# A change to a kernel

A Trainium2 kernel in raw Bass. Each change is traced through the code before it is run; then its result is given, and at the end why.

## The inputs

From the reference program:

~~~python
kernel_name = 'mk_gps_d1_gnn_r32_6d92fe'
~~~

The reference program's inputs, by name, type and shape:

~~~text
x: float32 [625, 1024]
src: int32 [10000]
dst: int32 [10000]
L0_gnn_W: float32 [4, 1024, 256]
L0_gnn_a_l: float32 [4, 256]
L0_gnn_a_r: float32 [4, 256]
L0_mix_w_qkv: float32 [1024, 3072]
L0_mix_w_o: float32 [1024, 1024]
L0_ffn_weight: float32 [1024, 1024]
L0_ffn_bias: float32 [1024]
~~~

## The kernel

This version passes the check below. Parts that the changes do not touch are left out, as marked.

~~~python
import concourse.bass as bass
from concourse import mybir
# ... lines 3 to 9 stand in the diff
    N, D = x.shape
    P = 125
    NT = N // P
    KT = D // 128
    HEADS, F = 4, 256
    CH = 512
    DK, PAIR = 64, 128
    NPAIR = D // PAIR
    HP = NPAIR // 2
    E = edges.shape[1]
    ET = E // P
    SEG = ET // NT
    QUAD = 4
    HALF = (N + 1) // 2 + 1
    NPAD = 2 * ((N + 1) // 2)
    BASE = 4096
    GROUP_SEGS = [(0, 1), (2, 3), (4,)]
    NG = len(GROUP_SEGS)
    assert max(len(g) for g in GROUP_SEGS) * SEG * P < BASE and NT * P == N and ET * P == E
    MAGIC = 12582912.0
# ... lines 30 to 32 left out
    Z_CH, KV_CH, Q_CH = 2, 4, 2
    RQ = (Z_CH + KV_CH) * KT
    UPS = 2 * NT
    NU = D // CH * KT
    ctx = ExitStack()
    with ctx:
# ... lines 39 to 45 stand in the diff
        def sb(name, shape, dtype=f32):
            return ctx.enter_context(nc.sbuf_tensor(name, shape, dtype))
        x_sb = at("x_sb", [P, NT, D], f32, 0)
        act_hi = at("act_hi", [128, KT, N], f32r, 20480)
        act_lo = at("act_lo", [128, KT, N], f32r, 40480)
        z_hi = at("z_hi", [P, NT, D], f32r, AREA)
# ... lines 52 to 59 stand in the diff
        dst_f = at("dst_f", [P, ET], f32, AREA + 57984)
        src_half = at("src_half", [P, ET], f32, AREA + 58304)
        src_worth = at("src_worth", [P, ET], f32, AREA + 58624)
        wo_hi = at("wo_hi", [128, KT, D], f32r, AREA)
        wo_lo = at("wo_lo", [128, KT, D], f32r, AREA + 32768)
# ... lines 65 to 76 stand in the diff
        exp_a = at("exp_a", [P, N], f32, GAT + 5024)
        exp_b = at("exp_b", [P, N], f32, GAT + 7552)
        prob = at("prob", [P, 2, N], f32, GAT + 10080)
        pt_hi = at("pt_hi", [P, NT, P], f32r, GAT + 15104)
# ... lines 81 to 96 stand in the diff
        bn = sb("bn", [P, 2, 6])
        mv = sb("mv", [P, NT, 2])
        ln = sb("ln", [P, NT, 9])
        elr = sb("elr", [P, NT, 2 * HEADS])
# ... lines 101 to 106 left out
        abs_sum = sb("abs_sum", [128, NU + 1])
        scales = sb("scales", [128, 8])
        ps = ctx.enter_context(nc.psum_tensor("ps", [128, 8, 512], f32))
        pt_ps = ps[:, 5:7, :].rearrange("p b (c q) -> p (b c) q", q=128)
        AGG = 7
# ... lines 112 to 117 stand in the diff
        consts = sem("consts")
        kv_zero = sem("kv_zero")
        idx = sem("idx")
        oh_ready, oh_used = sem("oh_ready"), sem("oh_used")
# ... lines 122 to 129 stand in the diff
        proj_done = sem("proj_done")
        z_hi_ready, z_used = sem("z_hi_ready"), sem("z_used")
        el = sem("el")
        el_ps, el_free = sem("el_ps"), sem("el_free")
# ... lines 134 to 137 left out
        agg_done, agg_free = sem("agg_done"), sem("agg_free")
        rs = sem("rs")
        kq_copy, kq_min, kq_exp, kq_ready = sem("kq_copy"), sem("kq_min"), sem("kq_exp"), sem("kq_ready")
        ones_v, kv_done, kv_free = sem("ones_v"), sem("kv_done"), sem("kv_free")
        qt_done, qt_free = sem("qt_done"), sem("qt_free")
        f_abs, fscale, fs_ps = sem("f_abs"), sem("fscale"), sem("fs_ps")
# ... lines 144 to 156 stand in the diff
        def unit(u):
            return u // NT, u % NT
        def stream_q(i):
            return RQ + i if i < QUAD else RQ + QUAD + 2 * (i - QUAD) + 1
        def stream_o(i):
            return RQ + QUAD + 2 * i if i < NU - QUAD else RQ + NU + i
        NSTREAM = RQ + 2 * NU
        EARLY = RQ + QUAD
        block = ctx.enter_context(nc.Block())
        @block.sync
        def _(sp):
            sp.dma_start(edge_i[:], edges.rearrange("a (p t) -> p a t", p=P)).then_inc(edges_in, 16)
            for t in range(NT):
                sp.dma_start(x_sb[:, t, :], x[t * P:(t + 1) * P, :]).then_inc(x_in[t], 16)
                if t < QUAD:
                    sp.dma_start(w_raw[:, t, :], weights[t]).then_inc(raw_in[t], 16)
            sp.dma_start(alr[:], bass.AP(a_lr.tensor, 0, [[0, P], [1, 2 * D]])).then_inc(alr_in, 16)
            def load_quad(q):
                for s in range(QUAD):
# ... lines 176 to 207 stand in the diff
                    sp.dma_start(out[t * P:(t + 1) * P, c * CH:(c + 1) * CH],
                                 x_sb[:, t, c * CH:(c + 1) * CH]).then_inc(stored, 16)
            sp.wait_ge(stored, 16 * 2 * NT)
        @block.gpsimd
        def _(pool):
# ... lines 213 to 215 left out
            pool.memset(ones[:], 1.0).then_inc(consts, 1)
            pool.memset(ident[:], 0.0).then_inc(consts, 1)
            pool.wait_ge(consts, 4)
# ... lines 219 to 229 stand in the diff
                                   w_hi[:, i % QUAD, :].bitcast(f32), ALU.subtract).then_inc(w_ready, 1)
            def lo_o(i):
                c, k = i // KT, i % KT
                pool.wait_ge(w_hi_ready, stream_o(i) + 1)
                pool.tensor_tensor(wo_lo[:, k, c * CH:(c + 1) * CH], w_raw[:, stream_o(i) % QUAD, :],
                                   wo_hi[:, k, c * CH:(c + 1) * CH].bitcast(f32),
                                   ALU.subtract).then_inc(w_ready, 1)
            for i in range(NU):
                lo_o(i)
                if i + QUAD < NU:
# ... lines 240 to 272 stand in the diff
                if k < KT - 1:
                    act.wait_ge(w_used, ci * (KT - 1) + (k + 1))
                else:
# ... lines 276 to 298 stand in the diff
                act.wait_ge(pr, un * 2 + 1)
                act.activation(exp_a[:], score[:, b, :], ACT.Exp, bias=sm[:, u, 2:3]).then_inc(exps, 1)
# ... lines 301 to 309 stand in the diff
                            act.activation(el_rows[:, a, :].rearrange("p (c q) -> p c q", q=P),
                                           pt_ps[:P, 0:NT, :P], ACT.Copy).then_inc(el_free, 1)
                        exps_of(0, j * UPS)
                    if g in UNIT_STEPS:
                        u = UNIT_STEPS.index(g)
                        act.wait_ge(pt_done, j * UPS + (u + 1))
                        act.wait_ge(agg_done, j * UPS + (u + 1))
# ... lines 317 to 372 stand in the diff
                    act.activation(act_hi[:, 4 * b:4 * b + 4, t * P:(t + 1) * P],
                                   ps[:, 4 + b, :].rearrange("p (c q) -> p c q", q=128)[:, :, :P],
                                   ACT.Copy).then_inc(attn_hi, 1)
# ... lines 376 to 381 stand in the diff
                c = ln[:, t, :]
                dve.reciprocal(c[:, 2:3], c[:, 1:2]).then_inc(signal, 1)
                dve.wait_ge(signal, n + 1)
                dve.tensor_tensor(c[:, 3:4], c[:, 2:3], c[:, 2:3], ALU.mult).then_inc(signal, 1)
                dve.wait_ge(signal, n + 2)
                dve.tensor_tensor(c[:, 4:5], c[:, 3:4], c[:, 0:1], ALU.mult).then_inc(signal, 1)
                dve.wait_ge(signal, n + 3)
                dve.tensor_scalar(c[:, 5:6], c[:, 4:5], -0.5, 1.5, ALU.mult, ALU.add).then_inc(signal, 1)
                dve.wait_ge(signal, n + 4)
                dve.tensor_tensor(c[:, 6:7], c[:, 5:6], c[:, 2:3], ALU.mult).then_inc(signal, 1)
                dve.wait_ge(signal, n + 5)
# ... lines 393 to 396 left out
            dve.wait_ge(idx, 3)
            dve.tensor_copy(src_half[:], half_i[:, 0, :]).then_inc(idx, 1)
# ... lines 399 to 442 stand in the diff
                pk, un, cs = packed[:, g, :, :], unpack[:], csum[:]
                dve.tensor_scalar(un, pk, -BASE / 2.0 + 48.0, 1.0 / BASE, ALU.add, ALU.mult).then_inc(up, 1)
# ... lines 445 to 473 left out
            with dve.Fori(0, Z_CH) as c:
                for nt in range(NT):
                    for a in range(2):
                        for side in range(2):
# ... lines 478 to 480 left out
                            dve.scalar_tensor_tensor(
                                out=junk[:], in0=tmp[:, nt, a * F:(a + 1) * F], scalar=1.0,
                                in1=alr[:, side, ds(c * CH + a * F, F)], op0=ALU.mult, op1=ALU.mult,
                                accum_out=elr[:, nt, ds(c * 2 + (side * HEADS + a), 1)]).then_inc(el, 1)
                    dve.wait_ge(el, (c * NT + nt) * ELS + (ELS + 1))
                    dve.wait_ge(z_hi_ready, c * NT + (nt + 1))
# ... lines 487 to 503 stand in the diff
                er = sm[:, u, 5:6]
                s0 = un * 6
                dve.tensor_scalar(er, elr[:, dt, ds(j * 2 + (HEADS + a), 1)], 0.0, None, ALU.add).then_inc(st, 1)
# ... lines 507 to 544 left out
            with dve.Fori(0, 2) as j:
# ... lines 546 to 564 left out
                for b in range(2):
                    dve.wait_ge(kv_done, j * 2 + (b + 2))
                    dve.wait_ge(kv_zero, 1)
                    for h in range(2):
                        rws = slice(h * DK, (h + 1) * DK)
                        src = ps[rws, 5 + b, :2 * (PAIR + 1)].rearrange("p (r f) -> p r f", f=PAIR + 1)
# ... lines 571 to 595 stand in the diff
                    dve.wait_ge(num_done, 3 * t + b + 1)
                    src = ps[:P, 5 + b, :n * (PAIR + 2)].rearrange("p (r f) -> p r f", f=PAIR + 2)
                    dve.tensor_scalar(den[:, t % 2, 6 * b:6 * b + 2 * n].rearrange("p (r h) -> p r h", h=2),
                                      src[:, :, PAIR:PAIR + 2], DEN_EPS, None, ALU.add).then_inc(at_v, 1)
# ... lines 600 to 617 left out
            def second_ln(t):
# ... lines 619 to 624 left out
                for h in range(2):
                    dve.bn_stats(bn[:, h, :], x_sb[:, t, h * CH:(h + 1) * CH]).then_inc(x1, 1)
                dve.wait_ge(x1, n + 4)
                dve.bn_aggr(mv[:, t, :], bn[:].rearrange("p a b -> p (a b)")).then_inc(x1, 1)
# ... lines 629 to 636 stand in the diff
            dve.wait_ge(kq_ready, 5 * NT)
            attention(0)
            attn_split(0)
            for t in range(NT):
# ... lines 641 to 648 stand in the diff
            dve.wait_ge(gm_ps, 1)
            dve.reduce_max(gmax[:], ps[0:1, 4, :P], axis=AX.X).then_inc(gm, 1)
            dve.wait_ge(gm_ps, 2)
            dve.tensor_scalar(scales[:P, 3:4], ps[:P, 5, 0:1], 1.0 / 127.0, None, ALU.mult).then_inc(gm, 1)
            dve.wait_ge(gm, 3)
            dve.reciprocal(scales[:P, 4:5], scales[:P, 3:4]).then_inc(quant, 1)
            dve.scalar_tensor_tensor(scales[:P, 5:6], scales[:P, 3:4], -1.0, scales[:P, 0:1],
                                     ALU.mult, ALU.mult).then_inc(quant, 1)
            dve.wait_ge(quant, 2)
# ... lines 658 to 677 stand in the diff
                    dve.wait_ge(ffn_done, 2 * t + c + 1)
                    dve.scalar_tensor_tensor(x_sb[:, t, c * CH:(c + 1) * CH], ps[:P, 2 * (t % 2) + c, :],
# ... lines 680 to 690 stand in the diff
            def three_pass(dst, a, b, first, last):
                pe.matmul(dst, a[0], b[0], start=first, stop=False)
                pe.matmul(dst, a[0], b[1], start=False, stop=False)
                return pe.matmul(dst, a[1], b[0], start=False, stop=last)
            def row_transposes(n):
# ... lines 696 to 707 stand in the diff
                    if g > 0:
# ... lines 709 to 728 stand in the diff
                for nt in range(NT):
                    if k == 0:
                        pe.wait_ge(bank_free, (ci + NG - 1) * NT + (nt + 1))
                    rws = slice(nt * P, (nt + 1) * P)
                    last = three_pass(ps[:P, nt, :], (act_hi[:, k, rws], act_lo[:, k, rws]),
                                      (w_hi[:, slot, :], w_lo[:, slot, :]), k == 0, k == KT - 1)
                    if k == KT - 1:
                        last.then_inc(proj_done, 1)
                if k < KT - 1:
                    last.then_inc(w_used, 1)
# ... lines 739 to 744 stand in the diff
            pe.sem_inc(kv_free, 1)
            with pe.Fori(0, 2) as j:
                for g in range(2 * KT):
                    u = UNIT_STEPS.index(g) if g in UNIT_STEPS else None
                    if u is not None:
# ... lines 750 to 752 left out
                        for s in range(NT):
                            last = pe.transpose(pt_ps[:P, s, :P], prob[:, u % 2, s * P:(s + 1) * P], ident[:P, :P])
# ... lines 755 to 777 left out
                for b in range(2):
                    for r in range(2):
                        pr_ = 2 * b + r
                        for nt in range(NT):
                            last = pe.matmul(ps[:, 5 + b, r * (PAIR + 1):(r + 1) * (PAIR + 1)],
# ... lines 783 to 806 stand in the diff
                    last = pe.matmul(ps[:P, 5 + b, i * (PAIR + 2):(i + 1) * (PAIR + 2)],
                                     q_t[:, r, t * P:(t + 1) * P], kv_blocks[:, r, :], start=True, stop=True)
                    if i == 2 or r == NPAIR - 1:
                        last.then_inc(num_done, 1)
            def attn_transposes(t):
                for b in range(2):
                    pe.wait_ge(attn_ready, 6 * (t + 1))
                    for c in range(4):
                        last = pe.transpose(ps[:, 4 + b, c * 128:c * 128 + P],
# ... lines 816 to 822 stand in the diff
                if t + 1 < NT:
                    pe.wait_ge(attn_lo, 2 * (t + 1))
# ... lines 825 to 866 left out
    rows, cols = w.shape
# ... lines 868 to 875 left out
    first = 4
# ... lines 877 to 904 left out
~~~

## The check

Each version is built for the chip and then run in the instruction-level simulator with its race detector on. The run must end, and the outputs must be finite and agree with the reference within bounds. A version can fail by a data race, a semaphore race, a deadlock, NaN or inf, wrong values, a read of memory that it has not written, or a refusal by the build. The simulator fills memory that was never written with NaN and refuses most reads of bytes that still belong to an earlier tile.

## Change 1, to the kernel above

~~~diff
--- before.py
+++ after.py
@@ -3,7 +3,7 @@
 from contextlib import ExitStack
 def gps_layer(nc, x, edges, a_lr, weights, ffn_weights, bias, out):
     f32, f32r, bf16 = mybir.dt.float32, mybir.dt.float32r, mybir.dt.bfloat16
-    f16, i16, i32 = mybir.dt.float16, mybir.dt.int16, mybir.dt.int32
+    f16, i16, i32, fp8 = mybir.dt.float16, mybir.dt.int16, mybir.dt.int32, mybir.dt.float8e4
     ALU, ACT = mybir.AluOpType, mybir.ActivationFunctionType
     AX = mybir.AxisListType
     ds = bass.ds
@@ -39,7 +39,8 @@
         base = (nc.sbuf_base + 31) // 32 * 32
         AREA = 60480
         RAW, WHI, WLO = 126016, 134208, 142400
-        KVO, CNT, MSK, ELB, GAT, TMP, END = 150592, 154752, 161024, 167296, 177312, 197472, 207712
+        KVO, CNT, MSK, ELB, GAT = 150592, 154752, 161024, 167296, 172320
+        PHI, TERN, TMP, FRAW, IOTA, END = 174752, 184992, 193184, 203424, 207520, 208800
         ctx.enter_context(nc.sbuf_tensor("arena", [128, END], mybir.dt.uint8))
         def at(name, shape, dtype, offset):
             return nc.alloc_sbuf_tensor_at(name, shape, dtype, offset=base + offset)
@@ -52,8 +53,10 @@
         z_lo = at("z_lo", [P, NT, D], f32r, AREA + 20480)
         k_sb = at("k_sb", [P, NT, CH], f32, AREA + 40960)
         v_sb = at("v_sb", [P, NT, HP, PAIR + 1], f32, AREA + 51200)
-        onehot_dst = at("onehot_dst", [P, QUAD, NPAD], bf16, AREA + 40960)
-        onehot_src = at("onehot_src", [P, QUAD, HALF], bf16, AREA + 45984)
+        onehot_dst = at("onehot_dst", [P, SEG, NPAD], bf16, AREA)
+        onehot_src = at("onehot_src", [P, SEG, HALF], bf16, AREA + 20032)
+        csum = at("csum", [P, NT, HALF], f32, AREA + 32768)
+        row_t_sb = at("row_t_sb", [128, 2, 4, P], f32, AREA + 40960)
         alr = at("alr", [P, 2, D], f32, AREA + 48512)
         edge_i = at("edge_i", [P, 2, ET], i32, AREA + 56704)
         half_i = at("half_i", [P, 2, ET], i32, AREA + 57344)
@@ -65,12 +68,11 @@
         w_raw = at("w_raw", [128, QUAD, CH], f32, RAW)
         w_hi = at("w_hi", [128, QUAD, CH], f32r, WHI)
         w_lo = at("w_lo", [128, QUAD, CH], f32r, WLO)
-        tern = at("tern", [128, KT, D], bf16, WHI)
+        tern = at("tern", [128, KT, D], fp8, TERN)
         kv_blocks = at("kv_blocks", [128, NPAIR, PAIR + 2], f32, KVO)
         counts = at("counts", [P, NT, NPAD], i16, CNT)
         no_edge = at("no_edge", [P, NT, NPAD], bf16, MSK)
         el_rows = at("el_rows", [P, 2, N], f32, ELB)
-        csum = at("csum", [P, NT, HALF], f32, ELB)
         q_t = at("q_t", [128, NPAIR, N], f32, CNT)
         packed = at("packed", [P, NG, NT, HALF], f32, GAT)
         score = at("score", [P, 2, N], f32, GAT)
@@ -81,16 +83,16 @@
         pt_lo = at("pt_lo", [P, NT, P], f32r, GAT + 17632)
         diag = at("diag", [P, 2, NT, P], f32, GAT + 10080)
         junk = at("junk", [P, F], f32, GAT)
-        mags = at("mags", [P, D], f32, RAW)
-        phi_q = at("phi_q", [P, NT, CH], f32, GAT)
-        f_raw = at("f_raw", [128, 2, CH], f32, GAT + 10240)
-        above = at("above", [128, 2, CH], bf16, GAT + 14336)
-        bias_sb = at("bias_sb", [P, D], f32, GAT)
-        quant_t = at("quant_t", [128, 2, KT, 128], bf16, GAT + 4096)
+        centred = at("centred", [P, NT, D], f32, RAW)
+        phi_q = at("phi_q", [P, NT, CH], f32, PHI)
+        f_raw = at("f_raw", [128, 2, CH], f32, FRAW)
+        above = at("above", [128, 2, CH], fp8, IOTA)
+        bias_sb = at("bias_sb", [P, D], f32, PHI)
+        quant_t = at("quant_t", [128, 2, KT, 128], bf16, PHI + 4096)
         tmp = at("tmp", [P, NT, CH], f32, TMP)
         unpack = at("unpack", [P, NT, HALF], f32, TMP)
         rows = at("rows", [P, 2, D], f32, TMP)
-        iota = sb("iota", [P, NPAD], f16)
+        iota = at("iota", [P, NPAD], f16, IOTA)
         ident = sb("ident", [128, 128])
         ones = sb("ones", [128, 128])
         zeros = sb("zeros", [P, P], f16)
@@ -112,6 +114,7 @@
         def sem(name):
             return ctx.enter_context(nc.semaphore(name))
         edges_in, alr_in, bias_in = sem("edges_in"), sem("alr_in"), sem("bias_in")
+        row_t_in = sem("row_t_in")
         x_in = [sem(f"x_in{t}") for t in range(NT)]
         raw_in = [sem(f"raw_in{s}") for s in range(QUAD)]
         f_in = [sem(f"f_in{s}") for s in range(2)]
@@ -122,8 +125,8 @@
         count_done = sem("count_done")
         bank_free = sem("bank_free")
         ln_a, ln_std = sem("ln_a"), sem("ln_std")
-        row_ready, row_t = sem("row_ready"), sem("row_t")
-        act_hi_ready, act_ready = sem("act_hi_ready"), sem("act_ready")
+        row_mid, row_ready, row_t = sem("row_mid"), sem("row_ready"), sem("row_t")
+        act_ready = sem("act_ready")
         up = sem("up")
         w_hi_ready, w_ready = sem("w_hi_ready"), sem("w_ready")
         w_used = sem("w_used")
@@ -144,13 +147,16 @@
         f_above, f_tern = sem("f_above"), sem("f_tern")
         num_done, at_v, attn_ready = sem("num_done"), sem("at_v"), sem("attn_ready")
         attn_t, attn_hi, attn_lo = sem("attn_t"), sem("attn_hi"), sem("attn_lo")
-        wo_done, x1, mags_ready = sem("wo_done"), sem("x1"), sem("mags_ready")
+        wo_done, x1, centred_in = sem("wo_done"), sem("x1"), sem("centred_in")
         gm, gm_ps = sem("gm"), sem("gm_ps")
         quant, quant_ps, quant_ready = sem("quant"), sem("quant_ps"), sem("quant_ready")
         biased, ffn_done, y_ready, stored = sem("biased"), sem("ffn_done"), sem("y_ready"), sem("stored")
         X1S = 14
+        LNS = 10
         ELS = 4
         EL0 = 1 + Z_CH * NT * ELS
+        QT_STEP = 2 * KT - NT
+        TERN_FIRST = 6
         NUNIT = HEADS * NT
         UNIT_STEPS = [5, 6, 7, 9, 10, 11, 12, 13, 14, 15]
         EL_STEP = 3
@@ -176,32 +182,31 @@
                     sp.wait_ge(w_ready, q * QUAD + (s + 1 - QUAD))
                     sp.dma_start(w_raw[:, s, :], weights[ds(q * QUAD + s, 1)].rearrange("a p n -> p (a n)"))\
                       .then_inc(raw_in[s], 16)
-            QA = EARLY // QUAD
-            with sp.Fori(1, QA + 1) as q:
-                load_quad(q)
-            sp.wait_ge(agg_done, NUNIT + 1)
             for s in range(2):
                 sp.dma_start(f_raw[:, s, :], ffn_weights[s]).then_inc(f_in[s], 16)
-            with sp.Fori(QA + 1, NSTREAM // QUAD) as q:
+            with sp.Fori(1, NU // 2) as h:
+                for s in range(2):
+                    sp.wait_ge(f_abs, h * 2 + (s - 1))
+                    sp.dma_start(f_raw[:, s, :], ffn_weights[ds(h * 2 + s, 1)].rearrange("a p n -> p (a n)"))\
+                      .then_inc(f_in[s], 16)
+            for s in range(2):
+                sp.wait_ge(f_abs, NU + s - 1)
+                sp.dma_start(f_raw[:, s, :], ffn_weights[s]).then_inc(f_in[s], 16)
+            QA = EARLY // QUAD + 1
+            with sp.Fori(1, QA) as q:
+                load_quad(q)
+            with sp.Fori(QA, NSTREAM // QUAD) as q:
                 load_quad(q)
                 for s in range(2):
-                    sp.wait_ge(f_abs, (q - QA) * 2 + (s - 1))
-                    sp.dma_start(f_raw[:, s, :],
-                                 ffn_weights[ds((q - QA) * 2 + s, 1)].rearrange("a p n -> p (a n)"))\
+                    u = (q - QA) * 2 + (s + 2)
+                    sp.wait_ge(f_tern, u - 1)
+                    sp.dma_start(f_raw[:, s, :], ffn_weights[ds(u, 1)].rearrange("a p n -> p (a n)"))\
                       .then_inc(f_in[s], 16)
-            for u in range(2 * (NSTREAM // QUAD - QA), NU):
-                sp.wait_ge(f_abs, u - 1)
-                sp.dma_start(f_raw[:, u % 2, :], ffn_weights[u]).then_inc(f_in[u % 2], 16)
-            for u in range(2):
-                sp.wait_ge(f_abs, NU + u - 1)
+            for u in range(2 + 2 * (NSTREAM // QUAD - QA), NU):
+                sp.wait_ge(f_tern, u - 1)
                 sp.dma_start(f_raw[:, u % 2, :], ffn_weights[u]).then_inc(f_in[u % 2], 16)
             sp.wait_ge(qt_done, 2 * NT)
             sp.dma_start(bias_sb[:], bass.AP(bias.tensor, 0, [[0, P], [1, D]])).then_inc(bias_in, 16)
-            with sp.Fori(1, NU // 2) as h:
-                for s in range(2):
-                    sp.wait_ge(f_tern, h * 2 + (s - 1))
-                    sp.dma_start(f_raw[:, s, :], ffn_weights[ds(h * 2 + s, 1)].rearrange("a p n -> p (a n)"))\
-                      .then_inc(f_in[s], 16)
             for t in range(NT):
                 for c in range(2):
                     sp.wait_ge(y_ready, 2 * t + c + 1)
@@ -219,11 +224,20 @@
             pool.affine_select(out=ident[:], in_=ident[:], compare_op=ALU.not_equal, fill=1.0, base=0,
                                pattern=[[-1, 128]], channel_multiplier=1).then_inc(consts, 1)
             pool.memset(kv_blocks[:], 0.0).then_inc(kv_zero, 1)
-            with pool.Fori(0, EARLY // QUAD) as q:
+            def lo_quad(q):
                 for s in range(QUAD):
                     pool.wait_ge(w_hi_ready, q * QUAD + (s + 1))
                     pool.tensor_tensor(w_lo[:, s, :], w_raw[:, s, :], w_hi[:, s, :].bitcast(f32),
                                        ALU.subtract).then_inc(w_ready, 1)
+            lo_quad(0)
+            for t in range(NT):
+                for b in range(2):
+                    pool.wait_ge(row_t_in, 2 * t + b + 1)
+                    sl = (slice(None), slice(4 * b, 4 * b + 4), slice(t * P, (t + 1) * P))
+                    pool.tensor_tensor(act_lo[sl], row_t_sb[:, b, :, :], act_hi[sl].bitcast(f32),
+                                       ALU.subtract).then_inc(act_ready, 1)
+            with pool.Fori(1, EARLY // QUAD) as q:
+                lo_quad(q)
             def lo_q(i):
                 pool.wait_ge(w_hi_ready, stream_q(i) + 1)
                 pool.tensor_tensor(w_lo[:, i % QUAD, :], w_raw[:, stream_q(i) % QUAD, :],
@@ -240,33 +254,58 @@
                     lo_q(i + QUAD)
             pool.wait_ge(bias_in, 16)
             for t in range(NT):
-                pool.wait_ge(quant, 3 + 2 * t + 1)
+                pool.wait_ge(centred_in, t + 1)
                 pool.tensor_tensor(x_sb[:, t, :], x_sb[:, t, :], bias_sb[:], ALU.add).then_inc(biased, 1)
         @block.scalar
         def _(act):
             def hi_unit(slot):
                 act.activation(w_hi[:, slot, :], w_raw[:, slot, :], ACT.Copy).then_inc(w_hi_ready, 1)
-            def ln_std_of(t):
-                act.wait_ge(ln_a, 9 * t + 4)
+            def row(t):
+                act.wait_ge(ln_a, LNS * t + 5)
                 act.activation(ln[:, t, 1:2], ln[:, t, 0:1], ACT.Sqrt).then_inc(ln_std, 1)
+                if t >= 2:
+                    act.wait_ge(row_t, 2 * (t - 1))
+                act.activation(rows[:, t % 2, :], x_sb[:, t, :], ACT.Identity, bias=ln[:, t, 7:8]).then_inc(row_mid, 1)
+                act.wait_ge(row_mid, t + 1)
+                act.wait_ge(ln_a, LNS * (t + 1))
+                act.activation(rows[:, t % 2, :], rows[:, t % 2, :], ACT.Identity, scale=ln[:, t, 6:7])\
+                   .then_inc(row_ready, 1)
             def split_rows(t):
                 for b in range(2):
+                    src = pt_ps[:, 4 * b:4 * b + 4, :P]
                     act.wait_ge(row_t, 2 * t + b + 1)
-                    act.activation(act_hi[:, 4 * b:4 * b + 4, t * P:(t + 1) * P], pt_ps[:, 4 * b:4 * b + 4, :P],
-                                   ACT.Copy).then_inc(act_hi_ready, 1)
+                    act.activation(act_hi[:, 4 * b:4 * b + 4, t * P:(t + 1) * P], src, ACT.Copy)
+                    if t >= 1:
+                        act.wait_ge(act_ready, 2 * (t - 1) + b + 1)
+                    act.activation(row_t_sb[:, b, :, :], src, ACT.Copy).then_inc(row_t_in, 1)
+            def copy_counts(g):
+                for nt in range(NT):
+                    act.wait_ge(count_done, g * NT + nt + 1)
+                    act.activation(packed[:, g, nt, :], ps[:P, nt, :HALF], ACT.Copy).then_inc(bank_free, 1)
+            def abs_of(us):
+                for u in us:
+                    act.wait_ge(f_in[u % 2], 16 * (u // 2 + 1))
+                    act.activation(f_raw[:, u % 2, :], f_raw[:, u % 2, :], ACT.Abs,
+                                   accum_out=abs_sum[:, u:u + 1]).then_inc(f_abs, 1)
             for s in range(QUAD):
                 act.wait_ge(raw_in[s], 16)
                 hi_unit(s)
-            for n in range(NT):
-                ln_std_of(n)
-                for g, segs in enumerate(GROUP_SEGS):
-                    if n == segs[-1]:
-                        for nt in range(NT):
-                            act.wait_ge(count_done, g * NT + nt + 1)
-                            act.activation(packed[:, g, nt, :], ps[:P, nt, :HALF], ACT.Copy).then_inc(bank_free, 1)
-                if n >= 1:
-                    split_rows(n - 1)
-            split_rows(NT - 1)
+            row(0)
+            split_rows(0)
+            row(1)
+            abs_of(range(0, 4))
+            copy_counts(0)
+            split_rows(1)
+            row(2)
+            abs_of(range(4, 10))
+            split_rows(2)
+            row(3)
+            row(4)
+            abs_of(range(10, NU))
+            copy_counts(1)
+            split_rows(3)
+            split_rows(4)
+            copy_counts(2)
             def step_split(ci, k, q):
                 s = k % QUAD
                 act.wait_ge(raw_in[s], q * 16 + 16)
@@ -276,23 +315,29 @@
                     act.wait_ge(proj_done, ci * NT + NT)
                 hi_unit(s)
             with act.Fori(0, Z_CH) as c:
-                for k in range(KT):
+                for k in range(KT - 1):
                     step_split(c, k, c * 2 + (k // QUAD + 1))
                 for nt in range(NT):
                     act.wait_ge(proj_done, c * NT + (nt + 1))
                     act.wait_ge(z_used, c * NT + (nt + 1))
                     act.activation(tmp[:, nt, :], ps[:P, nt, :], ACT.Copy).then_inc(bank_free, 1)
+                step_split(c, KT - 1, c * 2 + 2)
+                for nt in range(NT):
                     act.wait_ge(bank_free, (c + NG) * NT + (nt + 1))
                     act.activation(z_hi[:, nt, ds(c * CH, CH)], tmp[:, nt, :], ACT.Copy).then_inc(z_hi_ready, 1)
-            def phi(dst, round_):
-                for nt in range(NT):
+            def phi(dst, ci, round_, between=None):
+                def exp(nt):
                     act.wait_ge(kq_min, round_ * NT + (nt + 1))
                     act.activation(dst[:, nt, :], dst[:, nt, :], ACT.Exp).then_inc(kq_exp, 1)
-            def copy_banks(ci, round_):
                 for nt in range(NT):
                     act.wait_ge(proj_done, ci * NT + (nt + 1))
                     act.wait_ge(kq_ready, round_ * NT + (nt + 1))
                     act.activation(tmp[:, nt, :], ps[:P, nt, :], ACT.Copy).then_inc(bank_free, 1)
+                    if nt >= 1:
+                        exp(nt - 1)
+                if between:
+                    between()
+                exp(NT - 1)
             def exps_of(u, un):
                 b = u % 2
                 act.wait_ge(st, un * 6 + 6)
@@ -301,9 +346,6 @@
                 act.activation(exp_b[:], score[:, b, :], ACT.Exp, bias=sm[:, u, 3:4], scale=SLOPE).then_inc(exps, 1)
             with act.Fori(0, 2) as j:
                 for g in range(2 * KT):
-                    if g == KT:
-                        copy_banks(j * 2 + Z_CH, j)
-                        phi(k_sb, j)
                     if g == EL_STEP + 1:
                         for a in range(2):
                             act.wait_ge(el_ps, j * 2 + (a + 1))
@@ -317,56 +359,55 @@
                         act.activation(pt_hi[:], pt_ps[:P, 0:NT, :P], ACT.Copy).then_inc(pt_hi_ready, 1)
                         if u + 1 < UPS:
                             exps_of(u + 1, j * UPS + (u + 1))
-                    step_split(j * 2 + (Z_CH + g // KT), g % KT, (j * 2 + (Z_CH + g // KT)) * 2 + ((g % KT) // QUAD + 1))
-                for nt in range(NT):
-                    act.wait_ge(proj_done, (j * 2 + (Z_CH + 1)) * NT + (nt + 1))
-                    act.wait_ge(ones_v, 1)
-                    act.wait_ge(kv_done, j * 2 + 1)
-                    act.activation(v_sb[:, nt, :, 0:PAIR], ps[:P, nt, :].rearrange("p (r f) -> p r f", f=PAIR),
-                                   ACT.Copy).then_inc(bank_free, 1)
+                    def split():
+                        ci = j * 2 + (Z_CH + g // KT)
+                        step_split(ci, g % KT, ci * 2 + (g % KT // QUAD + 1))
+                    if g == KT - 1:
+                        phi(k_sb, j * 2 + Z_CH, j, split)
+                    elif g == 2 * KT - 1:
+                        for nt in range(NT):
+                            act.wait_ge(proj_done, (j * 2 + (Z_CH + 1)) * NT + (nt + 1))
+                            act.wait_ge(ones_v, 1)
+                            act.wait_ge(kv_done, j * 2 + 1)
+                            act.activation(v_sb[:, nt, :, 0:PAIR],
+                                           ps[:P, nt, :].rearrange("p (r f) -> p r f", f=PAIR),
+                                           ACT.Copy).then_inc(bank_free, 1)
+                        split()
+                    else:
+                        split()
             def hi_at(dst, pos):
                 act.wait_ge(raw_in[pos % QUAD], 16 * (pos // QUAD + 1))
                 act.activation(dst, w_raw[:, pos % QUAD, :], ACT.Copy).then_inc(w_hi_ready, 1)
-            def copy_q_t(c):
-                for t in range(NT):
-                    i = c * NT + t
-                    act.wait_ge(qt_done, i + 1)
-                    act.activation(q_t[:, HP * c:HP * c + HP, t * P:(t + 1) * P],
-                                   pt_ps[:, 4 * (i % 2):4 * (i % 2) + 4, :P], ACT.Copy).then_inc(qt_free, 1)
-            def abs_of(u):
-                act.wait_ge(f_in[u % 2], 16 * (u // 2 + 1))
-                act.activation(f_raw[:, u % 2, :], f_raw[:, u % 2, :], ACT.Abs,
-                               accum_out=abs_sum[:, u:u + 1]).then_inc(f_abs, 1)
-            act.wait_ge(agg_done, NUNIT + 1)
-            act.wait_ge(kv_done, 2 * 2 + 1)
-            for i in range(NU):
-                ci = Z_CH + KV_CH + i // KT
-                if i == KT:
-                    copy_banks(ci - 1, 2)
-                    phi(phi_q, 2)
-                if i == KT + 5:
-                    copy_q_t(0)
-                hi_at(wo_hi[:, i % KT, i // KT * CH:(i // KT + 1) * CH], stream_o(i))
+            def hi_q(i):
+                ci, k = Z_CH + KV_CH + i // KT, i % KT
                 if i + QUAD < NU:
-                    k = i % KT
                     if k < KT - 1:
                         act.wait_ge(w_used, ci * (KT - 1) + k + 1)
                     else:
                         act.wait_ge(proj_done, ci * NT + NT)
                     hi_at(w_hi[:, i % QUAD, :], stream_q(i + QUAD))
-                if i >= 2:
-                    abs_of(i - 2)
-            copy_banks(Z_CH + KV_CH + 1, 3)
-            phi(phi_q, 3)
-            for u in (NU - 2, NU - 1):
-                abs_of(u)
-            copy_q_t(1)
+            def copy_q_t(i):
+                c, t = i // NT, i % NT
+                act.wait_ge(qt_done, i + 1)
+                act.activation(q_t[:, HP * c:HP * c + HP, t * P:(t + 1) * P],
+                               pt_ps[:, 4 * (i % 2):4 * (i % 2) + 4, :P], ACT.Copy).then_inc(qt_free, 1)
+            act.wait_ge(agg_done, NUNIT + 1)
+            act.wait_ge(kv_done, 2 * 2 + 1)
+            for i in range(NU):
+                ci = Z_CH + KV_CH + i // KT
+                hi_at(wo_hi[:, i % KT, i // KT * CH:(i // KT + 1) * CH], stream_o(i))
+                if i % KT == KT - 1:
+                    phi(phi_q, ci, 2 + i // KT, lambda: hi_q(i))
+                else:
+                    hi_q(i)
+                if i >= QT_STEP:
+                    copy_q_t(i - QT_STEP)
+            for i in range(NT, 2 * NT):
+                copy_q_t(i)
             def second_ln(t):
                 act.wait_ge(x1, X1S * t + 7)
+                act.activation(centred[:, t, :], x_sb[:, t, :], ACT.Identity, bias=ln[:, t, 7:8]).then_inc(centred_in, 1)
                 act.activation(ln[:, t, 1:2], ln[:, t, 0:1], ACT.Sqrt).then_inc(ln_std, 1)
-                if t >= 1:
-                    act.wait_ge(x1, X1S * (t - 1) + 8)
-                act.activation(mags[:], x_sb[:, t, :], ACT.Abs, bias=ln[:, t, 7:8]).then_inc(mags_ready, 1)
             for t in range(NT):
                 for b in range(2):
                     act.wait_ge(attn_t, 2 * t + b + 1)
@@ -376,6 +417,14 @@
                 if t >= 1:
                     second_ln(t - 1)
             second_ln(NT - 1)
+            for t in range(NT):
+                for b in range(2):
+                    act.wait_ge(quant_ps, 2 * t + b + 1)
+                    if t >= 2:
+                        act.wait_ge(ffn_done, 2 * (t - 1))
+                    act.activation(quant_t[:, t % 2, 4 * b:4 * b + 4, :P],
+                                   ps[:, 6 + b, :].rearrange("p (c q) -> p c q", q=128)[:, :, :P],
+                                   ACT.Copy, bias=-MAGIC).then_inc(quant_ready, 1)
         @block.vector
         def _(dve):
             def rstd(t, signal, n):
@@ -399,44 +448,35 @@
             dve.tensor_scalar(src_worth[:], half_i[:, 1, :], float(BASE - 1), 1.0, ALU.mult, ALU.add).then_inc(idx, 1)
             dve.wait_ge(idx, 5)
             dve.wait_ge(consts, 5)
-            def lo_rows(t):
-                for b in range(2):
-                    dve.wait_ge(act_hi_ready, 2 * t + b + 1)
-                    sl = (slice(None), slice(4 * b, 4 * b + 4), slice(t * P, (t + 1) * P))
-                    dve.tensor_tensor(act_lo[sl], pt_ps[:, 4 * b:4 * b + 4, :P], act_hi[sl].bitcast(f32),
-                                      ALU.subtract).then_inc(act_ready, 1)
             def onehots(n):
                 with dve.Fori(n * SEG // QUAD, (n + 1) * SEG // QUAD) as q:
+                    slot = (q - n * SEG // QUAD) * QUAD
                     for s in range(QUAD):
                         dve.wait_ge(oh_used, q * QUAD + (s + 1))
-                        dve.tensor_scalar(onehot_dst[:, s, :], iota[:], dst_f[:, ds(q * QUAD + s, 1)], None,
+                        dve.tensor_scalar(onehot_dst[:, ds(slot + s, 1), :].rearrange("p a n -> p (a n)"), iota[:], dst_f[:, ds(q * QUAD + s, 1)], None,
                                           ALU.is_equal).then_inc(oh_ready, 1)
-                        dve.tensor_scalar(onehot_src[:, s, :], iota[:, :HALF], src_half[:, ds(q * QUAD + s, 1)],
+                        dve.tensor_scalar(onehot_src[:, ds(slot + s, 1), :].rearrange("p a n -> p (a n)"), iota[:, :HALF], src_half[:, ds(q * QUAD + s, 1)],
                                           src_worth[:, ds(q * QUAD + s, 1)], ALU.is_equal, ALU.mult)\
                            .then_inc(oh_ready, 1)
-            def layernorm(n):
-                if n >= 2:
-                    lo_rows(n - 2)
+            def statistics(n):
                 dve.wait_ge(x_in[n], 16)
                 for h in range(2):
                     dve.bn_stats(bn[:, h, :], x_sb[:, n, h * CH:(h + 1) * CH]).then_inc(ln_a, 1)
-                dve.wait_ge(ln_a, 9 * n + 2)
+                dve.wait_ge(ln_a, LNS * n + 2)
                 dve.bn_aggr(mv[:, n, :], bn[:].rearrange("p a b -> p (a b)")).then_inc(ln_a, 1)
-                dve.wait_ge(ln_a, 9 * n + 3)
+                dve.wait_ge(ln_a, LNS * n + 3)
                 dve.tensor_scalar(ln[:, n, 0:1], mv[:, n, 1:2], LN_EPS, None, ALU.add).then_inc(ln_a, 1)
+                dve.tensor_scalar(ln[:, n, 7:8], mv[:, n, 0:1], -1.0, None, ALU.mult).then_inc(ln_a, 1)
                 dve.wait_ge(ln_std, n + 1)
-                rstd(n, ln_a, 9 * n + 4)
-                if n >= 2:
-                    dve.wait_ge(row_t, 2 * (n - 1))
-                dve.tensor_scalar(rows[:, n % 2, :], x_sb[:, n, :], mv[:, n, 0:1], ln[:, n, 6:7],
-                                  ALU.subtract, ALU.mult).then_inc(row_ready, 1)
+                rstd(n, ln_a, LNS * n + 5)
             for n in range(NT - 1):
                 onehots(n)
-                layernorm(n)
-            layernorm(NT - 1)
+                statistics(n)
+            statistics(NT - 1)
             onehots(NT - 1)
-            lo_rows(NT - 2)
-            lo_rows(NT - 1)
+            dve.wait_ge(f_abs, NU)
+            dve.reduce_sum(abs_sum[:, NU:NU + 1], abs_sum[:, :NU], axis=AX.X).then_inc(fscale, 1)
+            dve.wait_ge(row_t, 2 * NT)
             ups = 0
             dve.wait_ge(bank_free, NG * NT)
             for g in range(NG):
@@ -487,17 +527,26 @@
                     dve.tensor_tensor(z_lo[:, nt, ds(c * CH, CH)], tmp[:, nt, :],
                                       z_hi[:, nt, ds(c * CH, CH)].bitcast(f32), ALU.subtract).then_inc(z_used, 1)
             dve.wait_ge(z_used, (1 + Z_CH) * NT)
+            dve.wait_ge(fs_ps, 1)
+            dve.tensor_scalar(scales[:, 0:1], ps[:, 7, 0:1], 1.0 / (D * D), None, ALU.mult).then_inc(fscale, 1)
+            dve.wait_ge(fscale, 2)
+            dve.tensor_scalar(scales[:, 1:2], scales[:, 0:1], 0.5, None, ALU.mult).then_inc(fscale, 1)
+            dve.tensor_scalar(scales[:, 2:3], scales[:, 0:1], -0.5, None, ALU.mult).then_inc(fscale, 1)
+            dve.wait_ge(fscale, 4)
             dve.sem_inc(kq_ready, NT)
             dve.memset(v_sb[:, :, :, PAIR:PAIR + 1], 1.0).then_inc(ones_v, 1)
             dve.sem_inc(pr, 1)
             def phi(dst, round_, ci):
+                def end(nt):
+                    dve.wait_ge(kq_exp, round_ * NT + (nt + 1))
+                    dve.scalar_tensor_tensor(dst[:, nt, :], tmp[:, nt, :], 1.0, dst[:, nt, :],
+                                             ALU.add, ALU.max).then_inc(kq_ready, 1)
                 for nt in range(NT):
                     dve.wait_ge(bank_free, (ci + NG) * NT + (nt + 1))
                     dve.tensor_scalar(dst[:, nt, :], tmp[:, nt, :], 0.0, None, ALU.min).then_inc(kq_min, 1)
-                for nt in range(NT):
-                    dve.wait_ge(kq_exp, round_ * NT + (nt + 1))
-                    dve.scalar_tensor_tensor(dst[:, nt, :], tmp[:, nt, :], 1.0, dst[:, nt, :],
-                                             ALU.add, ALU.max).then_inc(kq_ready, 1)
+                    if nt >= 1:
+                        end(nt - 1)
+                end(NT - 1)
             def scores(u, j):
                 a, dt = unit(u)
                 un = j * UPS + u
@@ -571,25 +620,23 @@
                         dst = kv_blocks[rws, ds(j * HP + 2 * b, 2), :]
                         dve.tensor_copy(dst[:, :, h * DK:(h + 1) * DK], src[:, :, h * DK:(h + 1) * DK]).then_inc(kv_free, 1)
                         dve.tensor_copy(dst[:, :, PAIR + h:PAIR + h + 1], src[:, :, PAIR:PAIR + 1]).then_inc(kv_free, 1)
-            phi(phi_q, 2, Z_CH + KV_CH)
-            phi(phi_q, 3, Z_CH + KV_CH + 1)
-            dve.wait_ge(f_abs, NU)
-            dve.reduce_sum(abs_sum[:, NU:NU + 1], abs_sum[:, :NU], axis=AX.X).then_inc(fscale, 1)
-            dve.wait_ge(fs_ps, 1)
-            dve.tensor_scalar(scales[:, 0:1], ps[:, 7, 0:1], 1.0 / (D * D), None, ALU.mult).then_inc(fscale, 1)
-            dve.wait_ge(fscale, 2)
-            dve.tensor_scalar(scales[:, 1:2], scales[:, 0:1], 0.5, None, ALU.mult).then_inc(fscale, 1)
-            dve.tensor_scalar(scales[:, 2:3], scales[:, 0:1], -0.5, None, ALU.mult).then_inc(fscale, 1)
-            dve.wait_ge(fscale, 4)
             def ternary(u):
                 b, c, k = u % 2, u // KT, u % KT
                 dve.wait_ge(f_in[b], 16 * ((NU + u) // 2 + 1))
                 if u >= 2:
                     dve.wait_ge(f_tern, u - 1)
-                dve.tensor_scalar(above[:, b, :], f_raw[:, b, :], scales[:, 1:2], None, ALU.is_gt).then_inc(f_above, 1)
+                dve.tensor_scalar(above[:, b, :], f_raw[:, b, :], scales[:, 1:2], None, ALU.is_gt,
+                                  saturate=False).then_inc(f_above, 1)
                 dve.wait_ge(f_above, u + 1)
                 dve.scalar_tensor_tensor(tern[:, k, c * CH:(c + 1) * CH], f_raw[:, b, :], scales[:, 2:3],
-                                         above[:, b, :], ALU.is_lt, ALU.subtract).then_inc(f_tern, 1)
+                                         above[:, b, :], ALU.is_lt, ALU.subtract,
+                                         saturate=False).then_inc(f_tern, 1)
+            for u in range(TERN_FIRST):
+                ternary(u)
+            phi(phi_q, 2, Z_CH + KV_CH)
+            for u in range(TERN_FIRST, NU):
+                ternary(u)
+            phi(phi_q, 3, Z_CH + KV_CH + 1)
             PB = [3, 3, 2]
             def attention(t):
                 for b, n in enumerate(PB):
@@ -629,8 +676,9 @@
                 dve.wait_ge(x1, n + 5)
                 dve.tensor_scalar(ln[:, t, 0:1], mv[:, t, 1:2], LN_EPS, None, ALU.add).then_inc(x1, 1)
                 dve.tensor_scalar(ln[:, t, 7:8], mv[:, t, 0:1], -1.0, None, ALU.mult).then_inc(x1, 1)
-                dve.wait_ge(mags_ready, t + 1)
-                dve.reduce_max(ln[:, t, 8:9], mags[:], axis=AX.X).then_inc(x1, 1)
+                dve.wait_ge(centred_in, t + 1)
+                dve.tensor_reduce(ln[:, t, 8:9], centred[:, t, :], axis=AX.X, op=ALU.max,
+                                  apply_absolute_value=True).then_inc(x1, 1)
                 dve.wait_ge(ln_std, NT + t + 1)
                 rstd(t, x1, n + 8)
                 dve.tensor_tensor(amax[:, t:t + 1], ln[:, t, 8:9], ln[:, t, 6:7], ALU.mult).then_inc(x1, 1)
@@ -641,8 +689,6 @@
                 if t + 1 < NT:
                     attention(t + 1)
                     attn_split(t + 1)
-                for u in range(4 * t, min(4 * t + 4, NU)):
-                    ternary(u)
                 second_ln(t)
             dve.wait_ge(x1, X1S * NT)
             dve.reduce_max(amax[:, NT:NT + 1], amax[:, :NT], axis=AX.X).then_inc(gm, 1)
@@ -658,20 +704,10 @@
             dve.tensor_scalar(ln[:, :, 5], ln[:, :, 6], scales[:P, 4:5], None, ALU.mult).then_inc(quant, 1)
             dve.wait_ge(quant, 3)
             def quantise(t):
-                if t >= 2:
-                    dve.wait_ge(quant_ps, 2 * (t - 1))
-                dve.tensor_scalar(rows[:, t % 2, :], x_sb[:, t, :], mv[:, t, 0:1], ln[:, t, 5:6],
-                                  ALU.subtract, ALU.mult).then_inc(quant, 1)
+                dve.tensor_scalar(rows[:, t % 2, :], centred[:, t, :], ln[:, t, 5:6], 127.0,
+                                  ALU.mult, ALU.min).then_inc(quant, 1)
                 dve.wait_ge(quant, 3 + 2 * t + 1)
-                dve.tensor_scalar(rows[:, t % 2, :], rows[:, t % 2, :], 127.0, MAGIC, ALU.min, ALU.add).then_inc(quant, 1)
-            def quantised(t):
-                for b in range(2):
-                    dve.wait_ge(quant_ps, 2 * t + b + 1)
-                    if t >= 2:
-                        dve.wait_ge(ffn_done, 2 * (t - 1))
-                    dve.tensor_scalar(quant_t[:, t % 2, 4 * b:4 * b + 4, :P],
-                                      ps[:, 6 + b, :].rearrange("p (c q) -> p c q", q=128)[:, :, :P],
-                                      MAGIC, -128.0, ALU.subtract, ALU.max).then_inc(quant_ready, 1)
+                dve.tensor_scalar(rows[:, t % 2, :], rows[:, t % 2, :], -128.0, MAGIC, ALU.max, ALU.add).then_inc(quant, 1)
             def finish(t):
                 dve.wait_ge(biased, t + 1)
                 for c in range(2):
@@ -680,11 +716,11 @@
                                              scales[:P, 5:6], x_sb[:, t, c * CH:(c + 1) * CH],
                                              ALU.mult, ALU.add).then_inc(y_ready, 1)
             quantise(0)
-            quantised(0)
+            quantise(1)
             for t in range(NT):
-                if t + 1 < NT:
-                    quantise(t + 1)
-                    quantised(t + 1)
+                if t + 2 < NT:
+                    dve.wait_ge(quant_ps, 2 * (t + 1))
+                    quantise(t + 2)
                 finish(t)
         @block.tensor
         def _(pe):
@@ -696,12 +732,24 @@
                 pe.wait_ge(row_ready, n + 1)
                 for b in range(2):
                     if n > 0:
-                        pe.wait_ge(act_ready, 2 * (n - 1) + b + 1)
+                        pe.wait_ge(row_t_in, 2 * (n - 1) + b + 1)
                     for c in range(4):
                         last = pe.transpose(pt_ps[:, 4 * b + c, :P],
                                             rows[:, n % 2, (4 * b + c) * 128:(4 * b + c + 1) * 128], ident[:P, :P])
                     last.then_inc(row_t, 1)
-            pe.sem_inc(oh_used, QUAD)
+            def count(n, first, end):
+                with pe.Fori(first // QUAD, end // QUAD) as q:
+                    slot = (q - n * SEG // QUAD) * QUAD
+                    for s in range(QUAD):
+                        pe.wait_ge(oh_ready, q * (2 * QUAD) + (2 * s + 2))
+                        for nt in range(NT):
+                            last = pe.matmul(
+                                ps[:P, nt, :HALF],
+                                onehot_dst[:, ds(slot + s, 1), nt * P:(nt + 1) * P].rearrange("p a n -> p (a n)"),
+                                onehot_src[:, ds(slot + s, 1), :].rearrange("p a n -> p (a n)"),
+                                start=False, stop=False)
+                        last.then_inc(oh_used, 1)
+            pe.sem_inc(oh_used, SEG)
             pe.wait_ge(consts, 5)
             for g, segs in enumerate(GROUP_SEGS):
                 for nt in range(NT):
@@ -709,20 +757,19 @@
                         pe.wait_ge(bank_free, (g - 1) * NT + nt + 1)
                     pe.matmul(ps[:P, nt, :HALF], zeros[:], iota[:, :HALF], start=True, stop=False)
                 for n in segs:
-                    with pe.Fori(n * SEG // QUAD, (n + 1) * SEG // QUAD) as q:
-                        for s in range(QUAD):
-                            pe.wait_ge(oh_ready, q * (2 * QUAD) + (2 * s + 2))
-                            for nt in range(NT):
-                                last = pe.matmul(ps[:P, nt, :HALF], onehot_dst[:, s, nt * P:(nt + 1) * P],
-                                                 onehot_src[:, s, :], start=False, stop=False)
-                            last.then_inc(oh_used, 1)
+                    if n >= 1:
+                        row_transposes(n - 1)
+                    first, half, end = (n * SEG + h * SEG // 2 for h in range(3))
+                    if n < NT - 1:
+                        count(n, first, end)
+                    else:
+                        count(n, first, half)
+                        row_transposes(n)
+                        count(n, half, end)
                     if n == segs[-1]:
                         for nt in range(NT):
                             pe.matmul(ps[:P, nt, :HALF], zeros[:], iota[:, :HALF], start=False,
                                       stop=True).then_inc(count_done, 1)
-                    if n >= 1:
-                        row_transposes(n - 1)
-            row_transposes(NT - 1)
             pe.wait_ge(act_ready, 2 * NT)
             def step(ci, k, unit_no, slot):
                 pe.wait_ge(w_ready, unit_no)
@@ -739,6 +786,8 @@
             with pe.Fori(0, Z_CH) as c:
                 for k in range(KT):
                     step(c, k, c * KT + (k + 1), k % QUAD)
+            pe.wait_ge(fscale, 1)
+            pe.matmul(ps[:, 7, 0:1], ones[:], abs_sum[:, NU:NU + 1], start=True, stop=True).then_inc(fs_ps, 1)
             pe.sem_inc(kv_done, 1)
             pe.sem_inc(agg_done, 1)
             pe.sem_inc(agg_free, 1)
@@ -783,24 +832,22 @@
                                              k_sb[:, nt, pr_ * PAIR:(pr_ + 1) * PAIR], v_sb[:, nt, pr_, :],
                                              start=nt == 0, stop=nt == NT - 1)
                     last.then_inc(kv_done, 1)
-            def q_transposes(c):
-                for t in range(NT):
-                    i = c * NT + t
-                    pe.wait_ge(kq_ready, (3 + c) * NT + t + 1)
-                    if i >= 2:
-                        pe.wait_ge(qt_free, i - 1)
-                    for r in range(4):
-                        last = pe.transpose(pt_ps[:, 4 * (i % 2) + r, :P], phi_q[:, t, r * 128:(r + 1) * 128],
-                                            ident[:P, :P])
-                    last.then_inc(qt_done, 1)
+            def q_transposes(i):
+                pe.wait_ge(kq_ready, 3 * NT + i + 1)
+                if i >= 2:
+                    pe.wait_ge(qt_free, i - 1)
+                for r in range(HP):
+                    last = pe.transpose(pt_ps[:, 4 * (i % 2) + r, :P], phi_q[:, i % NT, r * 128:(r + 1) * 128],
+                                        ident[:P, :P])
+                last.then_inc(qt_done, 1)
             for i in range(NU):
                 step(Z_CH + KV_CH + i // KT, i % KT, stream_q(i) + 1, i % QUAD)
-                if i == KT + 4:
+                if i == QT_STEP:
                     pe.wait_ge(kv_free, 2 * 8 + 1)
-                    q_transposes(0)
-            q_transposes(1)
-            pe.wait_ge(fscale, 1)
-            pe.matmul(ps[:, 7, 0:1], ones[:], abs_sum[:, NU:NU + 1], start=True, stop=True).then_inc(fs_ps, 1)
+                if i >= QT_STEP:
+                    q_transposes(i - QT_STEP)
+            for i in range(NT, 2 * NT):
+                q_transposes(i)
             def numerator(t):
                 for r in range(NPAIR):
                     b, i = r // 3, r % 3
@@ -816,7 +863,6 @@
                                             rows[:, t % 2, (4 * b + c) * 128:(4 * b + c + 1) * 128], ident[:P, :P])
                     last.then_inc(attn_t, 1)
             pe.wait_ge(qt_free, 2 * NT)
-            pe.wait_ge(fscale, 2)
             numerator(0)
             attn_transposes(0)
             for t in range(NT):
~~~

### Trace

1. Hunks, in order.
 - Dtypes: `fp8` is added.
 - Arena: `GAT` drops to 172320; `PHI`, `TERN`, `FRAW` and `IOTA` are new; `END` becomes 208800.
 - Tensors: one-hots get `SEG` slots at AREA. `csum` moves to AREA+32768. New `row_t_sb`, `centred`; `tern` and `above` become fp8; `iota` goes into the arena.
 - Semaphores: `row_t_in`, `row_mid` and `centred_in` are new; `act_hi_ready` and `mags_ready` go.
 - SP: all `f_raw` absolute loads come early; ternary loads are mixed into quads 14 to 19.
 - Pool: `act_lo` comes from `row_t_sb`.
 - ACT: normalises rows, interleaves `abs_of`, `phi` and `copy_q_t`, and writes `quant_t`.
 - DVE: `statistics`, early scales, pipelined `phi`, ternaries around `phi(phi_q, 2, ...)`.
 - PE: `count` over 16 slots, earlier row transposes, early `fs_ps`, `q_transposes(i)` after steps 11 to 15.

2. Sizes: `onehot_src` at +20032 equals 16*626*2, so SEG=16, with NT=5, N=625, HALF=314, NPAD=626, NU=16. `packed` takes 18840 bytes to 191160, below TMP. `pt_lo` ends at 172320+20132=192452, below 193184. `tern` takes 8192 from 184992 and ends at 193184 exactly. `tmp` ends at 203424, `f_raw` at 207520, `iota` at 208772. The old arena plus the separate `iota` needed 207712+1252, so the total shrinks.

3. One-hot reuse: `pe.sem_inc(oh_used, SEG)` gives 16. Item i waits for i+1, so item 16 (slot 0) needs one real release, and item 79 needs item 63 released. PE's last segment splits at 64, 72, 80. Slots and counts agree.

4. Does the new ACT order lock the start? ACT: row 0, split 0, row 1, abs, counts 0, split 1, row 2. PE needs `row_ready` 1 after count(0); split 0 follows. PE then needs `bank_free` from counts 0 before transposes of row 1; split 1 comes after counts 0. Row 4 waits `row_t` 6, which transposes of row 2 supply. The last segment transposes row 4 between its halves, and split 4 precedes counts 2. Every wait has an earlier supplier. `ln_a` now rises 5+5=10 per tile, as LNS says.

5. `act_hi` in `split_rows` carries no increment; only the following `row_t_sb` copy raises `row_t_in`. Pool reads both. The Trainium skill's PSUM page calls ScalarE's queue strict FIFO and says engine-attached updates fire on completion; it does not spell out that the earlier write has landed. This remains a mild doubt. `act_ready` protects `row_t_sb`, and `row_t_in` protects banks 5 and 6.

6. `f_raw` counts: u=2 waits `f_abs` 1, u=15 waits 14; the reload of slot 0 waits 15 and of slot 1 waits 16. Each slot has one load in flight. Ternary 0 waits 16*9=144, matching eight loads plus the reload.

7. Do ternary loads block the weight stream? At q=16, u=7 waits `f_tern` 6, reached by `TERN_FIRST` = 6. At q=17, u=8 waits 7, which lies after DVE's `phi(phi_q, 2, ...)`. That phi needs ACT to reach i=7, whose positions are `stream_o(7)`=66 and `stream_q(11)`=67, both in quad 16, already loaded. No cycle.

8. Bank 7: PE's `fs_ps` matmul writes it, and DVE reads it and waits `fscale` 2 before `scores`. Aggregation needs probabilities made from those scores. The lines between are left out, but the dependence on DVE's scores orders the bank.

9. Pipelined phi: ACT copies nt and then exponentiates nt-1; DVE takes min nt, then ends nt-1. Copy of `tmp[nt]` in round r waits `kq_ready` 5r+nt+1, which with the initial 5 is exactly the end of nt in round r-1. So `tmp` is guarded. What guards `dst`? For `phi_q`, round 3 writes over round 2's data, which PE must have transposed.

10. Reads by PE: QT_STEP = 16-5 = 11. The loop runs `step(...)`, then `q_transposes(i - QT_STEP)`. At i=11, after step 11, transpose 0 reads `phi_q[:, 0, :]`; at i=14 transpose 3 reads block 3; at i=15, after step 15, transpose 4 reads `phi_q[:, 4, :]`. Step 15 has k=7, so its matmuls raise `proj_done` to 36..40 before transpose 4 is issued.

11. Writes by DVE: `phi(phi_q, 3, Z_CH + KV_CH + 1)` waits `bank_free` (7+3)*5+nt+1, then `tensor_scalar(dst[:, nt, :], ...)`. For nt=4 that is 55, raised by ACT's copy of bank 4. That copy waits `proj_done` 40 and `kq_ready` 20. Neither follows transpose 4: `proj_done` 40 precedes it on PE, and `kq_ready` 20 is DVE's own round 2.

12. Is there another path from transpose 4 to that write? ACT at i=15 runs `hi_at`, then `phi(phi_q, ci, 3, ...)`, and only afterwards `copy_q_t(4)`, the wait for `qt_done` 5. At i=14 it waited for `qt_done` 4, covering blocks 0 to 3 only. DVE's preceding ternaries wait on `f_in` and `f_tern`. SP waits for `qt_done` 10 only before the bias. Before the change, `q_transposes(0)` followed step KT+4=12, so all five reads preceded step 15's `proj_done`; moving the last one past step 15 removed that guard.

13. The write and the read of `phi_q[:, 4, :]` therefore have no edge between them. PE probably reads first, since ACT must first copy five banks, so the values may survive; the order remains unsupported.

14. Remaining places. Transpose slots alternate banks 5 and 6 under `qt_free`. `iota` is last read before `bank_free` 15, which DVE waits for before `above` reuses it. `centred` over the weight slots follows the output projection. `quantise(t + 2)` waits `quant_ps` 2(t+1). Pool adds bias after `centred_in`. `saturate=False` and fp8 `tern` beside bf16 `quant_t` hold only -1, 0, 1; no printed rule refuses them.

15. Forecast: no deadlock found, and space fits. The firm fault is the unordered pair on `phi_q[:, 4, :]`, PE's fifth q transpose against DVE's round-3 min, present on every schedule as a missing edge. The `act_hi` copy without an increment is a weaker suspicion of the same kind. A race detector should report a data race.

Verdict before the run: it fails with a data race (chance of passing: 9 in 100).

### Result

The version failed with a data race.

~~~text
RaceCondition: Single-core race (core 0)
WRITE(phi_q_87) without proper synchronization with prior op READ(phi_q_87) which is PE instruction #1908, but this WRITE is only synchronized with PE instructions through #1907.
Prior Instruction I-5939 :  PE Matmult wait:S[qt_free]>=3 out=[dt.float32@ps_set+2560:[[4096, 128], [1, 125]]] in=[dt.float32@ident_set:[[128, 125], [1, 125]], dt.float32@phi_q_87_set+2048:[[2560, 125], [1, 128]]] start_tensor_calc=True stop_tensor_calc=True is_transpose=True tile_size=(128, 128) tile_position=(0, 0) 
Current Instruction I-3144 : DVE TensorScalarPtr wait:S[bank_free]>=55 out=[dt.float32@phi_q_87_set+2048:[[2560, 125], [1, 512]]] in=[dt.float32@tmp_92_set+2048:[[2560, 125], [1, 512]], 0] op0=AluOpType.min reverse0=False op1=AluOpType.bypass reverse1=False apply_transpose=False is_tensor_scalar_addr=False is_scalar_tensor_tensor=False is_tensor_tensor_scan=False negate_second_output=False  update:S[kq_min]++1
~~~

## Trying a fix

Steps 10 to 13 found this fault: PE #1908, the `qt_free` >= 3 instruction, is the last transpose of `q_transposes(4)`, and the DVE `min` waiting `bank_free` >= 55 overwrites that block. A repair must carry `qt_done` 5 to DVE before round 3 writes `phi_q`.

~~~diff
--- before.py
+++ after.py
@@ -637,4 +637,5 @@
             for u in range(TERN_FIRST, NU):
                 ternary(u)
+            dve.wait_ge(qt_done, NT)
             phi(phi_q, 3, Z_CH + KV_CH + 1)
             PB = [3, 3, 2]
~~~

The fifth `qt_done` increment sits on the last transpose of block 4, so every round-3 write, including the `Exp` behind `kq_min`, follows all five reads. No cycle appears: that transpose needs `kq_ready` 20 from DVE's finished round 2 and `qt_free` 3 from ACT at i=13. Increment 6 needs `kq_ready` 21, after the wait. The remaining risk is a later fault that this one hid, in the quantisation or the reused areas. Chance of passing: 86 in 100.

The patched version passed the check.

The run confirms that the printed race is gone and that the wait neither deadlocks nor uncovers another fault; the patched version was not run on a chip. The patch cures the fault. "the last transpose of `q_transposes(4)`" is false: `ps_set+2560` is r = 0, the first of four. "A repair must carry `qt_done` 5 to DVE before round 3 writes `phi_q`" is too strict: it is enough to order transpose 4 before the write of block 4, since ACT's wait for `qt_done` 4 at i=14 already covers blocks 0 to 3. The patch gives up the overlap of the round-3 mins of blocks 0 to 3 with transpose 4; a wait before block 4's min alone would keep it.

## Why change 1 failed

Rule, from the message and the code: the DVE write must be ordered after the PE read of the same block. In the passing kernel all five transposes of `q_transposes(0)` followed step 12, so the `proj_done` increments of step 15, through ACT's bank copies, covered them.

The edge is missing on a chip too; the Trainium skill's overview page calls unsynced concurrent access a real hazard. PE probably reads first, since the DVE write follows five bank copies. Harm on a chip: not run.

The trace in hindsight. The forecast was right. Steps 10 to 12 decided it: transpose 4 issued after step 15, the write's wait of 55, and ACT's `qt_done` 5 wait coming too late.

Step 14 is false in "bf16 `quant_t` hold only -1, 0, 1": `quantise` clamps to 127.0 and -128.0, so `quant_t` holds -128 to 127; only `tern` and `above` stay within -1 to 1.

Step 5's doubt, the `act_hi` copy without an increment, also stands in the patched version, so the checker accepts it; for a chip it stays open. That pass also closes, for the simulator, the doubts on space, fp8 operands and deadlock. Step 8 rested on left-out lines, as it said.

To carry over. When reads of a reused buffer are moved later on an engine, follow the waits of the buffer's next writer back to that engine. The last moved read must be ordered before an increment that those waits reach; otherwise it needs an edge of its own.
